# Sharing the first bf16 part of the gate tiles between the Scalar and Vector engines in the FFN's three-way split

A Trainium2 kernel in raw Bass, reviewed for correctness before it was run.

## The reference

~~~python
import numpy as np
import jax
import jax.numpy as jnp
def _softmax(x, axis=-1):
    return jax.nn.softmax(x, axis=axis)
def _gelu(x):
    return jax.nn.gelu(x, approximate=True)
def _silu(x):
    return jax.nn.silu(x)
def _sigmoid(x):
    return jax.nn.sigmoid(x)
def _layernorm(x, axis=-1, eps=1e-05):
    m = jnp.mean(x, axis=axis, keepdims=True)
    v = jnp.var(x, axis=axis, keepdims=True)
    return (x - m) / jnp.sqrt(v + eps)
def _scatter_add(tgt, idx, src, axis=0):
    return tgt.at[idx].add(src)
def _segment_sum(src, seg, n):
    return jax.ops.segment_sum(src, seg, n)
kernel_name = 'mk_seq_postln_d1_jaxref_r8_77414c'
def setup_inputs(seed: int=0):
    np.random.seed(seed)
    _w = jnp.asarray
    def _L0_attn_setup():
        import math
        import jax, jax.numpy as jnp
        import numpy as np
        EMBED_DIM = 128
        NUM_HEADS = 16
        HEAD_DIM = EMBED_DIM // NUM_HEADS
        def _xavier(key, fan_in, fan_out):
            lim = math.sqrt(6.0 / (fan_in + fan_out))
            return jax.random.uniform(key, (fan_out, fan_in), jnp.float32, -lim, lim)
        key = jax.random.key(seed)
        kx, kq, kk, kv, ko = jax.random.split(key, 5)
        B, L = (4, 256)
        x = jax.random.normal(kx, (B, L, EMBED_DIM), jnp.float32)
        return {'x': x, 'wq': _xavier(kq, EMBED_DIM, EMBED_DIM), 'bq': jnp.zeros((EMBED_DIM,), jnp.float32), 'wk': _xavier(kk, EMBED_DIM, EMBED_DIM), 'bk': jnp.zeros((EMBED_DIM,), jnp.float32), 'wv': _xavier(kv, EMBED_DIM, EMBED_DIM), 'bv': jnp.zeros((EMBED_DIM,), jnp.float32), 'wo': _xavier(ko, EMBED_DIM, EMBED_DIM), 'bo': jnp.zeros((EMBED_DIM,), jnp.float32)}
    _L0_attn_in = _L0_attn_setup()
    def _L0_ffn_setup():
        import jax, jax.numpy as jnp
        import numpy as np
        D_IN, D_HID = (128, 512)
        def _ternary(key, shape):
            return jax.random.randint(key, shape, -1, 2).astype(jnp.float32)
        def _tlin(x, w, s):
            return jnp.einsum('bsi,oi->bso', x, w) * s
        key = jax.random.key(seed)
        ks = jax.random.split(key, 12)
        inv = lambda fan: 1.0 / np.sqrt(fan).astype(np.float32)
        return {'x': jax.random.normal(ks[0], (4, 256, D_IN), dtype=jnp.float32), 'w1_w': _ternary(ks[1], (D_HID, D_IN)), 'w1_s': jax.random.uniform(ks[2], (D_HID,), dtype=jnp.float32) * inv(D_IN), 'w2_w': _ternary(ks[3], (D_HID, D_IN)), 'w2_s': jax.random.uniform(ks[4], (D_HID,), dtype=jnp.float32) * inv(D_IN), 'h1_w': _ternary(ks[5], (D_HID, D_HID)), 'h1_s': jax.random.uniform(ks[6], (D_HID,), dtype=jnp.float32) * inv(D_HID), 'h2_w': _ternary(ks[7], (D_HID, D_HID)), 'h2_s': jax.random.uniform(ks[8], (D_HID,), dtype=jnp.float32) * inv(D_HID), 'w3_w': _ternary(ks[9], (D_IN, D_HID)), 'w3_s': jax.random.uniform(ks[10], (D_IN,), dtype=jnp.float32) * inv(D_HID)}
    _L0_ffn_in = _L0_ffn_setup()
    _d = {'L0_attn_x': _L0_attn_in['x'], 'L0_attn_wq': _L0_attn_in['wq'], 'L0_attn_bq': _L0_attn_in['bq'], 'L0_attn_wk': _L0_attn_in['wk'], 'L0_attn_bk': _L0_attn_in['bk'], 'L0_attn_wv': _L0_attn_in['wv'], 'L0_attn_bv': _L0_attn_in['bv'], 'L0_attn_wo': _L0_attn_in['wo'], 'L0_attn_bo': _L0_attn_in['bo'], 'L0_ffn_w1_w': _L0_ffn_in['w1_w'], 'L0_ffn_w1_s': _L0_ffn_in['w1_s'], 'L0_ffn_w2_w': _L0_ffn_in['w2_w'], 'L0_ffn_w2_s': _L0_ffn_in['w2_s'], 'L0_ffn_h1_w': _L0_ffn_in['h1_w'], 'L0_ffn_h1_s': _L0_ffn_in['h1_s'], 'L0_ffn_h2_w': _L0_ffn_in['h2_w'], 'L0_ffn_h2_s': _L0_ffn_in['h2_s'], 'L0_ffn_w3_w': _L0_ffn_in['w3_w'], 'L0_ffn_w3_s': _L0_ffn_in['w3_s']}
    _x0 = _d['L0_attn_x']
    _d['L0_attn_x'] = jax.random.normal(jax.random.fold_in(jax.random.key(seed), 1), (2, 1024, 128), dtype=_x0.dtype)
    del _x0
    return _d
def reference(L0_attn_x, L0_attn_wq, L0_attn_bq, L0_attn_wk, L0_attn_bk, L0_attn_wv, L0_attn_bv, L0_attn_wo, L0_attn_bo, L0_ffn_w1_w, L0_ffn_w1_s, L0_ffn_w2_w, L0_ffn_w2_s, L0_ffn_h1_w, L0_ffn_h1_s, L0_ffn_h2_w, L0_ffn_h2_s, L0_ffn_w3_w, L0_ffn_w3_s):
    def _L0_attn_ref(x, wq, bq, wk, bk, wv, bv, wo, bo):
        import math
        import jax, jax.numpy as jnp
        import numpy as np
        EMBED_DIM = 128
        NUM_HEADS = 16
        HEAD_DIM = EMBED_DIM // NUM_HEADS
        def _xavier(key, fan_in, fan_out):
            lim = math.sqrt(6.0 / (fan_in + fan_out))
            return jax.random.uniform(key, (fan_out, fan_in), jnp.float32, -lim, lim)
        B, L, D = x.shape
        H, Dh = (NUM_HEADS, HEAD_DIM)
        def proj(w, b):
            return (jnp.einsum('bld,ed->ble', x, w) + b).reshape(B, L, H, Dh).transpose(0, 2, 1, 3)
        q, k, v = (proj(wq, bq), proj(wk, bk), proj(wv, bv))
        scale = 1.0 / math.sqrt(H)
        scores = jnp.einsum('bhqd,bhkd->bhqk', q, k) * scale
        attn = jax.nn.softmax(scores, axis=-1)
        out = jnp.einsum('bhqk,bhkd->bhqd', attn, v)
        out = out.transpose(0, 2, 1, 3).reshape(B, L, D)
        return jnp.einsum('bld,ed->ble', out, wo) + bo
    def _L0_ffn_ref(x, w1_w, w1_s, w2_w, w2_s, h1_w, h1_s, h2_w, h2_s, w3_w, w3_s):
        import jax, jax.numpy as jnp
        import numpy as np
        D_IN, D_HID = (128, 512)
        def _ternary(key, shape):
            return jax.random.randint(key, shape, -1, 2).astype(jnp.float32)
        def _tlin(x, w, s):
            return jnp.einsum('bsi,oi->bso', x, w) * s
        h = jax.nn.silu(_tlin(x, w1_w, w1_s)) * _tlin(x, w2_w, w2_s)
        h = jax.nn.gelu(_tlin(h, h1_w, h1_s), approximate=False)
        h = jax.nn.gelu(_tlin(h, h2_w, h2_s), approximate=False)
        return _tlin(h, w3_w, w3_s)
    x = L0_attn_x
    x = _layernorm(x + _L0_attn_ref(x, L0_attn_wq, L0_attn_bq, L0_attn_wk, L0_attn_bk, L0_attn_wv, L0_attn_bv, L0_attn_wo, L0_attn_bo), axis=-1)
    x = _layernorm(x + _L0_ffn_ref(x, L0_ffn_w1_w, L0_ffn_w1_s, L0_ffn_w2_w, L0_ffn_w2_s, L0_ffn_h1_w, L0_ffn_h1_s, L0_ffn_h2_w, L0_ffn_h2_s, L0_ffn_w3_w, L0_ffn_w3_s), axis=-1)
    return x
_drawn_inputs = setup_inputs
def setup_inputs(seed=0):
    import zlib
    import numpy as np
    out = dict(_drawn_inputs(seed))
    spreads = {'L0_attn_bq': (0.0, 0.8),
     'L0_attn_bk': (0.0, 0.8),
     'L0_attn_bv': (0.0, 0.1),
     'L0_attn_bo': (0.0, 0.1)}
    factors = {'L0_ffn_w1_w': 8.0,
     'L0_ffn_w1_s': 8.0,
     'L0_ffn_w2_w': 8.0,
     'L0_ffn_w2_s': 8.0,
     'L0_ffn_h1_w': 8.0,
     'L0_ffn_h1_s': 8.0,
     'L0_ffn_h2_w': 8.0,
     'L0_ffn_h2_s': 8.0,
     'L0_ffn_w3_w': 8.0,
     'L0_ffn_w3_s': 8.0}
    for name, (base, spread) in spreads.items():
        noise = np.random.default_rng([zlib.crc32(name.encode()), seed]).standard_normal(out[name].shape)
        drawn = base * np.exp(spread * noise) if base else spread * noise
        out[name] = jnp.asarray(drawn.astype(out[name].dtype))
    for name, factor in factors.items():
        out[name] = (out[name] * factor).astype(out[name].dtype)
    return out
~~~

## The kernel before

This version passed the check below.

Parts that the change does not touch are left out, as marked.

~~~python
from contextlib import ExitStack
import concourse.bass as bass
from concourse import mybir
ALU = mybir.AluOpType
ACT = mybir.ActivationFunctionType
AX = mybir.AxisListType
F32 = mybir.dt.float32
BF16 = mybir.dt.bfloat16
P = 128
B, L, D = 2, 1024, 128
H, DH = 16, 8
HID = 512
TOK = B * L
SCALE = 1.0 / H ** 0.5
EPS = 1e-5
C = 512
NC_ = TOK // C
HG = 4
NG = H // HG
G_ALL = B * NG
QC = L // C
U_ALL = G_ALL * QC
KT = L // P
PARTS = 3
ROWS = DH * PARTS * PARTS
MROWS = ROWS + PARTS
QT = C // P
TURNS = HG * QT
LEAD = 7
TSTEP = 5
PER = 4
STEPS = PER * KT
ITERS = U_ALL // PER
LOAD_INC = [16 * (PARTS + 1), 16 * PARTS]
STORE_INC = 16 * PARTS
MROW_INC = 16
MT = HID // P
TILES = C // P
ST_BANK = [0, 1, 7, 1]
MAX_BANK, PV_BANK, T_BANK = 2, 6, 7
JOB_BANKS = [0, 1, 6, 7]
WO_BANK, X1T_BANK, INEXACT_BANK = [2, 3, 6, 7], [5, 4, 6, 7], 4
GATE_BANK, GELU_BANK, W3_BANK = 0, 4, 0
SLICE = {"w1": 0, "w2": 1, "h1": 2, "h2": 2 + MT, "w3": 2 + 2 * MT}
SLICES = 3 + 2 * MT
WINDOWS = (2, 3, 4, 2)
FLAGGED = 8
ORDER = [("gate", 0), ("gate", 1), ("h1", 0), ("h1", 1), ("gate", 2), ("gate", 3)]
ORDER += [("h1", c) for c in (2, 3)] + [("h2", c) for c in range(NC_)]
RING = 4
MOVES = [(0, 0, 8), (1, 0, 6), (1, 6, 7), (1, 7, 8)]
MOVED = [16 * HG * NG, 16 * HG * (NG - 1), 16 * HG, 16 * HG]
PIECES = [(3, 0, 2), (3, 2, 4)]
DVE_JOBS = [0, 1, 2]
JOBS = [("k", 0), ("k", 1), ("q", 0), ("q", 1), ("k", 2), ("k", 3), ("q", 2), ("q", 3)]
def build(nc, xT, x, wqT, wkT, wvT, woT, bq, bk, bv, bo, w1T, w2T, h1T, h2T, w3T,
          w1s, w2s, h1s, h2s, w3s, k_dram, q_dram, den_dram, out):
    with ExitStack() as ctx:
        def sb(name, shape, dt=F32):
            return ctx.enter_context(nc.sbuf_tensor(name, shape, dt))
        def sem(name):
            return ctx.enter_context(nc.semaphore(name))
        xT_sb = sb("xT_sb", [P, TOK])
        xres = sb("xres", [P, TOK // P, D])
        wq_sb, wk_sb, wv_sb = (sb(f"w{n}_sb", [P, D]) for n in "qkv")
        wo_sb = wq_sb
        w_sb = sb("w_sb", [P, SLICES, HID])
        w_first = sb("w_first", [P, SLICES, HID], BF16)
        w_more = w_sb[:, :, :].rearrange("p n c -> p (n c)").bitcast(BF16)\
            .rearrange("p (n a c) -> p n a c", a=2, c=HID)
        w_left = sb("w_left", [P, HID])
        bq_sb, bk_sb = sb("bq_sb", [P, 1]), sb("bk_sb", [P, 1])
        bv_bc, bo_bc, s3_bc = (sb(n, [P, D]) for n in ("bv_bc", "bo_bc", "s3_bc"))
        s_sb = {n: sb(f"{n}_sb", [P, MT]) for n in ("w1s", "w2s", "h1s", "h2s")}
        ident, ident_bf = sb("ident", [P, P]), sb("ident_bf", [P, P], BF16)
        arena = [sb(f"arena{n}", [P, PARTS * MT * TOK], BF16) for n in range(2)]
        hid = [a[:, :].rearrange("p (i m t) -> p i m t", i=PARTS, m=MT) for a in arena]
        qk = arena[0][:, 0:4 * HG * L]
        qx = qk[:, 0:2 * HG * L].rearrange("p (s c h t) -> p s c h t", s=2, c=QC, h=HG)
        kx = qk[:, 2 * HG * L:4 * HG * L].rearrange("p (s h t) -> p s h t", s=2, h=HG)
        proj = arena[0][:, 4 * HG * L:].bitcast(F32).rearrange("p (n c) -> p n c", c=C)
        attn = arena[1][:, 0:2 * U_ALL * C].bitcast(F32).rearrange("p (u c) -> p u c", c=C)
        probs = arena[1][:, 2 * U_ALL * C:].bitcast(F32).rearrange("p (s h c) -> p s h c", s=2, h=HG)
        prt = sb("prt", [P, 2 * PARTS * TOK], BF16)
        part = {n: prt[:, a * PARTS * TOK:(a + 1) * PARTS * TOK].rearrange("p (i t) -> p i t", i=PARTS)
                for a, n in enumerate("qk")}
        den = prt[:, 0:2 * TOK].bitcast(F32)
        x1T = prt[:, 2 * TOK:5 * TOK].rearrange("p (i t) -> p i t", i=PARTS)
        gate = prt[:, 5 * TOK:6 * TOK].bitcast(F32).rearrange("p (s c) -> p s c", s=2)
        attn_c = xT_sb
        den_c = [sb(f"den_c{n}", [P, 16 * k]) for n, k in enumerate((8, 6, 1, 1))]
# ... lines 92 to 98 left out
        x1 = v_sb[:, :, :, :].rearrange("p g k e -> p (g k e)").rearrange("p (t d) -> p t d", d=D)
        hf = sb("hf", [P, RING, C])
        nonzero = hf[:, :, :].rearrange("p n c -> p (n c)").bitcast(BF16)\
            .rearrange("p (n c) -> p n c", c=HID)
        ones = sb("ones", [P, 1], BF16)
# ... lines 104 to 110 left out
        ps = ctx.enter_context(nc.psum_tensor("ps", [P, 8, C], F32))
        ps_t = ps[:, T_BANK, :].bitcast(BF16)[:, 0:P]
        in_x = [sem(f"in_x{c}") for c in range(NC_)]
        in_k, in_q, in_v = sem("in_k"), sem("in_q"), sem("in_v")
        in_bk, in_bq = sem("in_bk"), sem("in_bq")
# ... lines 116 to 129 left out
        k_out = [sem(f"k_out{b}") for b in range(B)]
        q_out = [sem(f"q_out{c}") for c in range(NC_)]
        rows_in = [[sem(f"rows_in{s}{c}") for c in range(QC)] for s in range(2)]
        v_staged = sem("v_staged")
        max_scores = sem("max_scores")
        max_taken = sem("max_taken")
        msplit_step = sem("msplit_step")
        max_split = sem("max_split")
        max_turned = sem("max_turned")
        max_copied = sem("max_copied")
        mrow_in = [sem(f"mrow_in{s}") for s in range(2)]
        scores = sem("scores")
        exp_done = sem("exp_done")
        pv_done = sem("pv_done")
        unit_out = sem("unit_out")
        moved = [sem(f"moved{n}") for n in range(len(MOVES))]
        den_in = [sem(f"den_in{n}") for n in range(len(MOVES))]
        den_ready = sem("den_ready")
        den_out = sem("den_out")
        den_back = [sem(f"den_back{n}") for n in range(len(MOVES))]
        xres_ready = sem("xres_ready")
        in_w = sem("in_w")
        w_step = sem("w_step")
        flagged = sem("flagged")
        counted = sem("counted")
        inexact_set = sem("inexact_set")
        chunk_normed = sem("chunk_normed")
        wo_done = sem("wo_done")
        z_step = sem("z_step")
        z_ready = sem("z_ready")
        stats_ready = sem("stats_ready")
        var_ready = sem("var_ready")
        pow_step = sem("pow_step")
        rstd_ready = sem("rstd_ready")
        x1_ready = sem("x1_ready")
        x1_turned = sem("x1_turned")
        x1_split = sem("x1_split")
        x1T_ready = sem("x1T_ready")
        tile_mm = sem("tile_mm")
        tile_act = sem("tile_act")
        gated = sem("gated")
        part1 = sem("part1")
        left1 = sem("left1")
        part2 = sem("part2")
        hid_ready = sem("hid_ready")
        last_step = sem("last_step")
        last_ready = sem("last_ready")
        w3_done = sem("w3_done")
        out_ready = sem("out_ready")
        out_in = sem("out_in")
        block = ctx.enter_context(nc.Block())
        @block.sync
        def _(sp):
            xT_c = xT.rearrange("p (c t) -> c p t", c=NC_)
            sp.dma_start(xT_sb[:, 0:C], xT_c[0]).then_inc(in_x[0], 16)
            sp.dma_start(bk_sb[:], bk).then_inc(in_bk, 16)
            sp.dma_start(xT_sb[:, C:2 * C], xT_c[1]).then_inc(in_x[1], 16)
            sp.dma_start(bq_sb[:], bq).then_inc(in_bq, 16)
            sp.dma_start(wv_sb[:], wvT).then_inc(in_v, 16)
            for c in range(2, NC_):
                sp.dma_start(xT_sb[:, c * C:(c + 1) * C], xT_c[c]).then_inc(in_x[c], 16)
            sp.dma_start(bv_bc[:], bv.partition_broadcast(P)).then_inc(in_v, 16)
            def store_k(b, i):
                sp.dma_start(k_dram[i, :, b * NG:(b + 1) * NG].rearrange("d g h t -> (g h) d t"),
                             part["k"][:, i, b * L:(b + 1) * L]).then_inc(k_out[b], 16)
            def store_q(c, i):
                b, qc = c // QC, c % QC
                sp.dma_start(q_dram[i, :, qc, b * NG:(b + 1) * NG].rearrange("d g h t -> (g h) d t"),
                             part["q"][:, i, c * C:(c + 1) * C]).then_inc(q_out[c], 16)
            def load_k(g, slot):
                src = k_dram[:, :, bass.ds(g, 1)].rearrange("j d o h t -> o (j d) (h t)")
                sp.dma_start(kx[0:ROWS, slot].rearrange("r h t -> r (h t)"),
                             src.broadcast_to([PARTS, PARTS * DH, HG * L])).then_inc(rows_in[slot][0], 16)
            def load_q(g, slot, qc):
                for i in range(PARTS):
                    r = slice(DH * PARTS * i, DH * PARTS * (i + 1))
                    src = q_dram[i, :, qc, bass.ds(g, 1)].rearrange("d o h t -> o d (h t)")
                    sp.dma_start(qx[r, slot, qc].rearrange("r h t -> r (h t)"),
                                 src.broadcast_to([PARTS, DH, HG * C])).then_inc(rows_in[slot][qc], 16)
            def load_rows(g, slot):
                load_k(g, slot)
                load_q(g, slot, 0)
# ... lines 212 to 218 left out
            for i in range(PARTS):
                if i == 0:
                    sp.wait_ge(split_act, 2)
                else:
                    sp.wait_ge(split_dve, 4 + i)
                store_k(0, i)
            for i in range(PARTS):
                if i == 0:
                    sp.wait_ge(split_act, 3)
                else:
                    sp.wait_ge(split_dve, 7 + i)
                store_q(0, i)
# ... lines 231 to 282 left out
            def spread(n):
                b, u0, u1 = MOVES[n]
                sp.wait_ge(den_ready, n + 1)
                g0, g1 = u0 // QC, (u1 + QC - 1) // QC
                t0, t1 = (0, L) if u1 - u0 >= QC else (u0 % QC * C, u0 % QC * C + C)
                dram = den_dram[b, :, g0:g1, t0:t1]
                sp.dma_start(dram, den_c[n][:, :]).then_inc(den_out, 16)
# ... lines 290 to 320 left out
            def store(n, c, t0, t1):
                sp.wait_ge(out_ready, n + 1)
                at = bass.ds(c * TILES + t0, t1 - t0)
                sp.dma_start(out_t[:, at, :], xres[:, at, :]).then_inc(out_in, 16)
            with sp.Fori(0, NC_ - 1) as c:
                store(c, c, 0, TILES)
            for n, (c, t0, t1) in enumerate(PIECES):
                store(n + NC_ - 1, c, t0, t1)
            sp.wait_ge(out_in, 16 * (NC_ - 1 + len(PIECES)))
        @block.scalar
        def _(act):
# ... lines 332 to 338 left out
            for n, (name, c) in enumerate(JOBS):
# ... lines 340 to 342 left out
                nc.scalar.activation(proj[:, n, :], ps[:, JOB_BANKS[n % 4], :], ACT.Identity,
                                     bias=(bq_sb if name == "q" else bk_sb)[:, 0:1]).then_inc(proj_ready, 1)
                act.wait_ge(proj_ready, n + 1)
                nc.scalar.activation(part[name][:, 0, c * C:(c + 1) * C], proj[:, n, :],
# ... lines 347 to 356 left out
            def units(i, last):
                for k in range(STEPS):
                    if not (last and k == STEPS - 1):
                        exps(i, k + 1, (0, 1, 2))
                    if k % KT == KT - 1:
                        act.wait_ge(pv_done, i * STEPS + k + 1)
                        nc.scalar.activation(attn_flat[:, bass.ds(i * (PER * C) + k // KT * C, C)],
                                             ps[:, PV_BANK, :], ACT.Copy).then_inc(unit_out, 1)
                    if not (last and k == STEPS - 1):
                        exps(i, k + 1, (3,))
                    if k % KT == TSTEP and not (last and k // KT == PER - 1):
                        copy_max(i, k // KT + 1)
            copy_max(0, 0)
            exps(0, 0)
            with act.Fori(0, ITERS - 1) as i:
                units(i, False)
            units(ITERS - 1, True)
            def first(order, name, c, m):
                at = order * MT + m
                act.wait_ge(tile_mm, at + 1)
                if name == "gate":
                    if c > 0 or m >= 2:
                        act.wait_ge(gated, c * MT + m - 1)
                    nc.scalar.activation(gate[:, m % 2, :], ps[:, GATE_BANK + 2 * (m % 2), :], ACT.Silu,
                                         scale=s_sb["w1s"][:, m:m + 1]).then_inc(tile_act, 1)
                else:
                    act.wait_ge(hid_ready, at - RING + 1)
                    nc.scalar.activation(hf[:, m % RING, :], ps[:, GELU_BANK + m % 2, :], ACT.Gelu,
                                         scale=s_sb[name + "s"][:, m:m + 1]).then_inc(tile_act, 1)
            def second(order, name, c, m):
                if name == "gate":
                    act.wait_ge(gated, c * MT + m + 1)
                else:
                    act.wait_ge(tile_act, order * MT + m + 1)
                nc.scalar.activation(hid[name == "h1"][:, 0, m, bass.ds(c * C, C)], hf[:, m % RING, :],
                                     ACT.Copy).then_inc(part1, 1)
            def third(order, name, c, m):
                act.wait_ge(left1, order * MT + m + 1)
                nc.scalar.activation(hid[name == "h1"][:, 1, m, bass.ds(c * C, C)], hf[:, m % RING, :],
                                     ACT.Copy).then_inc(part2, 1)
            def steps(tiles, arena_from=None):
                for n in range(len(tiles) + 2):
                    if n < len(tiles):
                        if n == arena_from:
                            for k in range(len(MOVES)):
                                act.wait_ge(moved[k], MOVED[k])
                                act.wait_ge(den_in[k], 64)
                        first(*tiles[n])
                    if 0 <= n - 1 < len(tiles):
                        second(*tiles[n - 1])
                    if n >= 2:
                        third(*tiles[n - 2])
                    if n + 1 < len(tiles) and tiles[n + 1][1] != tiles[n][1]:
                        warm(ACT.Silu if tiles[n + 1][1] == "gate" else ACT.Gelu)
            warm(ACT.Silu)
            act.wait_ge(in_ffn, 80)
            steps([(order, name, c, m) for order, (name, c) in enumerate(ORDER[0:6]) for m in range(MT)],
                  ORDER.index(("h1", 0)) * MT)
            warm(ACT.Gelu)
            with act.Fori(2, NC_) as c:
                steps([(c + 4, "h1", c, m) for m in range(MT)])
            with act.Fori(0, NC_ - 1) as c:
                steps([(c + 8, "h2", c, m) for m in range(MT)])
            last = (len(ORDER) - 1, "h2", NC_ - 1)
            for m in range(MT):
                first(*last, m)
                second(*last, m)
                if m > 0:
                    third(*last, m - 1)
        @block.gpsimd
        def _(pool):
            nc.gpsimd.memset(zeros[:], 0.0).then_inc(zeros_set, 1)
            nc.gpsimd.memset(ones[:], 1.0).then_inc(ones_set, 1)
            none = zeros[:, 0:1].broadcast_to([P, C])
            def split(n, steps, done):
                name, c = JOBS[n]
                at = slice(c * C, (c + 1) * C)
                pool.wait_ge(split_act, n + 1)
                nc.gpsimd.tensor_tensor(proj[:, n, :], proj[:, n, :], part[name][:, 0, at],
                                        ALU.subtract).then_inc(steps, 1)
                pool.wait_ge(steps, done + 1)
                nc.gpsimd.tensor_tensor(part[name][:, 1, at], proj[:, n, :], none, ALU.add).then_inc(steps, 1)
                pool.wait_ge(steps, done + 2)
                nc.gpsimd.tensor_tensor(part[name][:, 2, at], proj[:, n, :], part[name][:, 1, at],
                                        ALU.subtract).then_inc(steps, 1)
            nc.gpsimd.memset(ident[:], 1.0).then_inc(ident_ready, 1)
            pool.wait_ge(ident_ready, 1)
            nc.gpsimd.affine_select(out=ident[:], in_=ident[:], compare_op=ALU.is_equal, fill=0.0, base=0,
# ... lines 445 to 480 left out
            split(7, split_pool, 9)
            pool.wait_ge(v_ready, NC_)
            def split_w(n):
                w, first, second, third = w_sb[:, n, :], w_first[:, n, :], w_more[:, n, 0, :], w_more[:, n, 1, :]
# ... lines 485 to 508 left out
            def third_x1(c):
                pool.wait_ge(x1_split, 3 * c + 3)
                nc.gpsimd.tensor_tensor(x1T[:, 2, c * C:(c + 1) * C], xr[:, c % 2, :],
                                        x1T[:, 1, c * C:(c + 1) * C], ALU.subtract).then_inc(x1T_ready, 1)
            def thirds(order, name, c, tiles=MT):
                dst = hid[name == "h1"]
                for m in range(tiles):
                    pool.wait_ge(part2, order * MT + m + 1)
                    nc.gpsimd.tensor_tensor(dst[:, 2, m, bass.ds(c * C, C)], hf[:, m % RING, :],
                                            dst[:, 1, m, bass.ds(c * C, C)], ALU.subtract)\
                      .then_inc(hid_ready, 1)
# ... lines 520 to 532 left out
            for c in (0, 1):
                third_x1(c)
            thirds(0, "gate", 0)
            thirds(1, "gate", 1)
            for c in (2, 3):
                rstds(c, c % 2, TILES)
# ... lines 539 to 541 left out
            thirds(3, "h1", 1)
            thirds(4, "gate", 2)
            thirds(5, "gate", 3)
            with pool.Fori(2, NC_) as c:
                thirds(c + 4, "h1", c)
            thirds(8, "h2", 0)
            for c in range(1, NC_):
                thirds(c + 8, "h2", c, MT if c < NC_ - 1 else MT - 1)
                rstds(c + (NC_ - 1), (c - 1) % 2, TILES)
            for n, (c, t0, t1) in enumerate(PIECES):
                rstds(n + 2 * NC_ - 1, 1 - n, t1 - t0)
        @block.vector
        def _(dve):
            nc.vector.memset(kx[64:MROWS, 0, :, :], 1.0).then_inc(rows_set[0], 1)
            def split(n):
                name, c = JOBS[n]
                at = slice(c * C, (c + 1) * C)
                done = 3 * DVE_JOBS.index(n)
                dve.wait_ge(split_act, n + 1)
                nc.vector.tensor_tensor(proj[:, n, :], proj[:, n, :], part[name][:, 0, at],
                                        ALU.subtract).then_inc(split_dve, 1)
                dve.wait_ge(split_dve, done + 1)
                nc.vector.tensor_copy(part[name][:, 1, at], proj[:, n, :]).then_inc(split_dve, 1)
                dve.wait_ge(split_dve, done + 2)
                nc.vector.tensor_tensor(part[name][:, 2, at], proj[:, n, :], part[name][:, 1, at],
                                        ALU.subtract).then_inc(split_dve, 1)
            for n in DVE_JOBS:
                split(n)
            dve.wait_ge(in_v, 32)
            for c in range(NC_):
                dve.wait_ge(v_proj, c + 1)
                b, k0 = c // (NC_ // B), (c % (NC_ // B)) * TILES
                nc.vector.tensor_tensor(
                    v_sb[:, b * NG:(b + 1) * NG, k0:k0 + TILES, :],
                    ps[:, MAX_BANK + c, :].rearrange("p (t g e) -> p g t e", t=TILES, g=NG),
# ... lines 577 to 579 left out
            def turn(i, t):
                dve.wait_ge(max_scores, i * (PER * TURNS) + t + 1)
                if t % TURNS == 0 and t >= 2 * TURNS:
                    dve.wait_ge(max_split, i * PER + t // TURNS - 1)
                bank = MAX_BANK + 2 * (t % 2)
                nc.vector.tensor_reduce(negmax[:, t // TURNS % 2, t % TURNS:t % TURNS + 1],
                                        ps[:, bank:bank + 2, :], AX.XY, ALU.max, negate=True)\
                  .then_inc(max_taken, 1)
# ... lines 588 to 593 left out
            def invert(n):
                dve.wait_ge(den_in[n], 64)
                nc.vector.reciprocal(den_c[n][:], den_c[n][:]).then_inc(den_ready, 1)
            def norm(c):
                if c == 0:
# ... lines 599 to 606 left out
                at = slice(c * C, (c + 1) * C)
                nc.vector.tensor_tensor(attn_c[:, at], attn_c[:, at], den[:, at], ALU.mult)\
                  .then_inc(chunk_normed, 1)
            def flag(n0, n1):
                dve.wait_ge(w_step, 4 * n1)
                nc.vector.tensor_scalar(nonzero[:, 0:n1 - n0, :], w_more[:, n0:n1, 0, :], 0.0, None,
                                        ALU.not_equal).then_inc(flagged, 1)
            def statistics(n, slot, psum, add, scaled=False):
                tiles = add.shape[1]
                zc = z[:, slot, 0:tiles]
                psum = psum.rearrange("p (t d) -> p t d", t=tiles)
                if scaled:
                    nc.vector.tensor_tensor(zc, psum, s3_bc[:, :].unsqueeze(1).broadcast_to([P, tiles, D]),
                                            ALU.mult).then_inc(z_step, 1)
                    dve.wait_ge(z_step, n - (NC_ - 1))
                nc.vector.tensor_tensor(zc, zc if scaled else psum, add, ALU.add).then_inc(z_ready, 1)
                dve.wait_ge(z_ready, n + 1)
                for t in range(tiles):
                    ins = nc.vector.bn_stats(stats[:, t, :], zc[:, t, :])
                ins.then_inc(stats_ready, 1)
                dve.wait_ge(stats_ready, n + 1)
                for t in range(tiles):
                    ins = nc.vector.bn_aggr(mv[:, slot, t, :], stats[:, t, :])
                ins.then_inc(var_ready, 1)
            def normalize(n, slot, dst):
                dve.wait_ge(rstd_ready, n + 1)
                for t in range(dst.shape[1]):
                    ins = nc.vector.tensor_scalar(dst[:, t, :], z[:, slot, t, :], mv[:, slot, t, 0:1],
                                                  rstd[:, slot, t:t + 1], ALU.subtract, ALU.mult)
                return ins
            def first_stats(c):
                dve.wait_ge(wo_done, c + 1)
                if c == 0:
                    dve.wait_ge(xres_ready, 1)
                if c >= 2:
                    dve.wait_ge(x1T_ready, c - 1)
                statistics(c, c % 2, ps[:, WO_BANK[c], :], xres[:, c * TILES:(c + 1) * TILES, :])
            def first_apply(c):
                if c == 0:
                    dve.wait_ge(v_staged, G_ALL)
                normalize(c, c % 2, x1[:, c * TILES:(c + 1) * TILES, :]).then_inc(x1_ready, 1)
            def split_x1(c):
                at = slice(c * C, (c + 1) * C)
                bank = ps[:, X1T_BANK[c], :]
                dve.wait_ge(x1_turned, c + 1)
                nc.vector.tensor_copy(x1T[:, 0, at], bank).then_inc(x1_split, 1)
                dve.wait_ge(x1_split, 3 * c + 1)
                nc.vector.tensor_tensor(xr[:, c % 2, :], bank, x1T[:, 0, at], ALU.subtract)\
                  .then_inc(x1_split, 1)
                dve.wait_ge(x1_split, 3 * c + 2)
                nc.vector.tensor_copy(x1T[:, 1, at], xr[:, c % 2, :]).then_inc(x1_split, 1)
            def gate_tile(order, c, m):
                at = order * MT + m
                dve.wait_ge(tile_act, at + 1)
                if order > 0:
                    dve.wait_ge(hid_ready, at - RING + 1)
                nc.vector.scalar_tensor_tensor(
                    out=hf[:, m % RING, :], in0=ps[:, GATE_BANK + 2 * (m % 2) + 1, :],
                    scalar=s_sb["w2s"][:, m:m + 1], in1=gate[:, m % 2, :],
                    op0=ALU.mult, op1=ALU.mult).then_inc(gated, 1)
            def leave(order, name, c, m):
                dve.wait_ge(part1, order * MT + m + 1)
                nc.vector.tensor_tensor(hf[:, m % RING, :], hf[:, m % RING, :],
                                        hid[name == "h1"][:, 0, m, bass.ds(c * C, C)], ALU.subtract)\
                  .then_inc(left1, 1)
            def steps(chunks, between={}):
                tiles = [(order, name, c, m) for order, name, c in chunks for m in range(MT)]
                for n in range(len(tiles) + 1):
                    if n < len(tiles):
                        order, name, c, m = tiles[n]
                        if name == "gate":
                            gate_tile(order, c, m)
                    if n > 0:
                        leave(*tiles[n - 1])
                    if n in between:
                        between[n]()
            for k in range(STEPS):
                for t in (TURNS + LEAD + 2 * k, TURNS + LEAD + 2 * k + 1):
                    if t < PER * TURNS:
                        turn(ITERS - 1, t)
                if k == KT:
                    invert(0)
            norm(0)
            norm(1)
            flag(0, FLAGGED)
            first_stats(0)
            invert(1)
            first_apply(0)
            dve.wait_ge(counted, 1)
            flag(FLAGGED, SLICES)
            first_stats(1)
            dve.wait_ge(counted, 2)
            nc.vector.tensor_reduce(any_more[:], ps[0:1, INEXACT_BANK, :], AX.X, ALU.max)\
              .then_inc(flagged, 1)
            dve.wait_ge(flagged, 3)
            nc.vector.tensor_scalar(inexact[:], any_more[:], 0.0, None, ALU.is_gt).then_inc(inexact_set, 1)
            first_apply(1)
            split_x1(0)
            invert(2)
            split_x1(1)
            dve.wait_ge(in_ffn, 80)
            steps([(0, "gate", 0), (1, "gate", 1)], {MT: lambda: invert(3), MT + 2: lambda: norm(2)})
            norm(3)
            first_stats(2)
# ... lines 711 to 715 left out
            split_x1(3)
            steps([(3, "h1", 1), (4, "gate", 2), (5, "gate", 3)])
            with dve.Fori(2, NC_) as c:
                steps([(c + 4, "h1", c)])
            pieces = [(c, 0, TILES, W3_BANK + (c + 1) % 2, c % 2) for c in range(NC_ - 1)]
            pieces += [(c, t0, t1, W3_BANK + 2 + n, 1 - n) for n, (c, t0, t1) in enumerate(PIECES)]
            def last_stats(n):
                c, t0, t1, bank, slot = pieces[n]
                dve.wait_ge(w3_done, n + 1)
                statistics(n + NC_, slot, ps[:, bank, 0:(t1 - t0) * P],
                           x1[:, c * TILES + t0:c * TILES + t1, :], True)
            def last_apply(n):
                c, t0, t1, bank, slot = pieces[n]
                normalize(n + NC_, slot, xres[:, c * TILES + t0:c * TILES + t1, :]).then_inc(out_ready, 1)
            steps([(8, "h2", 0)])
            for c in (1, 2):
# ... lines 732 to 734 left out
            steps([(11, "h2", 3)])
            at = slice((NC_ - 1) * C, NC_ * C)
            dve.wait_ge(left1, len(ORDER) * MT)
            nc.vector.tensor_copy(hid[0][:, 1, MT - 1, at], hf[:, (MT - 1) % RING, :]).then_inc(last_step, 1)
            dve.wait_ge(last_step, 1)
            nc.vector.tensor_tensor(hid[0][:, 2, MT - 1, at], hf[:, (MT - 1) % RING, :],
                                    hid[0][:, 1, MT - 1, at], ALU.subtract).then_inc(last_ready, 1)
            last_stats(2)
            last_stats(3)
# ... lines 744 to 749 left out
        def _(pe):
            for n, (name, c) in enumerate(JOBS):
# ... lines 752 to 756 left out
                if n >= 4:
                    pe.wait_ge(proj_ready, n - 3)
                nc.tensor.matmul(ps[:, JOB_BANKS[n % 4], :], (wq_sb if name == "q" else wk_sb)[:],
                                 xT_sb[:, c * C:(c + 1) * C], start=True, stop=True).then_inc(job_done, 1)
                if n == 3:
                    pe.wait_ge(in_v, 32)
                    for c in range(NC_):
                        pe.wait_ge(in_x[c], 16)
                        for t in range(TILES):
# ... lines 766 to 788 left out
            def score(i, k, h, last=False):
                w, kt = k // KT, k % KT
                slot, qc = w // QC % 2, w % QC
                if k > 0 or h == 3:
                    pe.wait_ge(exp_done, i * (STEPS * HG) + k * HG + (1 - HG, 0, 3 - HG, 2)[h])
                if h == 2 and kt == TSTEP + 2 and not (last and w == PER - 1):
                    pe.wait_ge(max_copied, i * PER + w + 2)
                if kt == 0 and h == 0:
                    pe.wait_ge(mrow_in[w % 2], i * (PER // 2 * MROW_INC) + (w // 2 + 1) * MROW_INC)
                nc.tensor.matmul(ps[:, ST_BANK[h], :], kx[0:MROWS, slot, h, kt * P:(kt + 1) * P],
                                 qx[0:MROWS, slot, qc, h, :], start=True, stop=True)\
                  .then_inc(scores, 1)
            def product(i, k):
                w, kt = k // KT, k % KT
                if kt == 0 and w % QC == 0:
                    pe.wait_ge(v_staged, i * (PER // QC) + w // QC + 1)
                pe.wait_ge(exp_done, i * (STEPS * HG) + k * HG + HG)
# ... lines 806 to 809 left out
                ins.then_inc(pv_done, 1)
            pe.wait_ge(v_ready, NC_)
            def busy(n):
                for _ in range(n):
                    nc.tensor.matmul(ps[:, PV_BANK, :], part["k"][:, 0, 0:P], part["k"][:, 0, 0:C],
                                     start=True, stop=True)
            for t in range(TURNS + LEAD):
# ... lines 817 to 820 left out
                if t == TURNS + 2:
                    pe.wait_ge(proj_ready, len(JOBS))
                    pe.wait_ge(ident_ready, 3)
                    turn_max(0, 0)
# ... lines 825 to 852 left out
            def count(n0, n1):
                pe.wait_ge(flagged, 1 if n0 == 0 else 2)
                for n in range(n0, n1):
                    ins = nc.tensor.matmul(ps[0:1, INEXACT_BANK, :], ones[:], nonzero[:, n - n0, :],
                                           start=(n == 0), stop=(n == SLICES - 1))
                ins.then_inc(counted, 1)
            BEHIND = {STEPS - 9: (out_proj, 0), STEPS - 8: (out_proj, 1),
                      STEPS - 7: (count, 0, FLAGGED), STEPS - 5: (count, FLAGGED, SLICES),
                      STEPS - 4: (turn_x1, 0), STEPS - 2: (turn_x1, 1)}
            def units(i, last):
                for k in range(STEPS):
                    more = not (last and k == STEPS - 1)
                    t = TURNS + LEAD + 2 * k
                    end = PER * TURNS if last else 2 * PER * TURNS
                    for h in (0, 1, 2):
                        if more:
# ... lines 869 to 876 left out
                    if t + 1 < end:
                        turn(i, t + 1, 0)
                        turn(i, t + 1, 1)
                    if k % KT == TSTEP and not (last and k // KT == PER - 1):
                        turn_max(i, k // KT + 1)
                    if last and k in BEHIND:
                        stage, *of = BEHIND[k]
                        stage(*of)
# ... lines 885 to 889 left out
            def product_sum(dst, ks, operands):
                def product(a, j, k, start, stop):
                    stationary, moving = operands(a, j, k)
                    return nc.tensor.matmul(dst, stationary, moving, start=start, stop=stop)
                for k in range(ks):
                    for j in range(PARTS):
                        if (k, j) != (ks - 1, PARTS - 1):
                            product(0, j, k, k + j == 0, False)
                with pe.If(more_parts > 0):
                    for a in range(1, PARTS):
                        for k in range(ks):
                            for j in range(PARTS):
                                product(a, j, k, False, False)
                return product(0, PARTS - 1, ks - 1, False, True)
            def weight(a, n, cols):
                return w_first[:, n, cols] if a == 0 else w_more[:, n, a - 1, cols]
            def gate_tile(c, m):
# ... lines 907 to 912 left out
                ins.then_inc(tile_mm, 1)
            def gelu_tile(order, name, c, m):
                cols, src = slice(m * P, (m + 1) * P), hid[name == "h2"]
                pe.wait_ge(tile_act, order * MT + m - 1)
                product_sum(ps[:, GELU_BANK + m % 2, :], MT,
                            lambda a, j, k: (weight(a, SLICE[name] + k, cols), src[:, j, k, bass.ds(c * C, C)]))\
# ... lines 919 to 942 left out
            def w3_products(c, bank, t0, t1):
                pe.wait_ge(hid_ready, min((c + 9) * MT, len(ORDER) * MT - 1))
                for t in range(t0, t1):
                    at = slice(c * C + t * P, c * C + (t + 1) * P)
# ... lines 947 to 959 left out
def kernel(L0_attn_x, L0_attn_wq, L0_attn_bq, L0_attn_wk, L0_attn_bk, L0_attn_wv, L0_attn_bv,
# ... lines 961 to 983 left out
    args = {n: nc.dram_tensor(f"in_{n}", a.shape, F32, kind="ExternalInput").ap() for n, a in arrays.items()}
    k_dram = nc.dram_tensor("parts_k", (PARTS, DH, G_ALL, HG, L), BF16, kind="Internal").ap()
    q_dram = nc.dram_tensor("parts_q", (PARTS, DH, QC, G_ALL, HG, C), BF16, kind="Internal").ap()
    den_dram = nc.dram_tensor("den", (B, HG, NG, L), F32, kind="Internal").ap()
    out = nc.dram_tensor("out", (TOK, D), F32, kind="ExternalOutput").ap()
# ... lines 989 to 992 left out
~~~

## The change

Each hidden tile is split into three bf16 parts so that the FFN matmuls keep near-fp32 accuracy, and until now the Scalar engine made the first part of every tile. The change gives the odd gate tiles' first part to the Vector engine, inside `leave`, right before its own subtraction. A new semaphore `part1_dve` orders that copy before the subtraction. `act_parts` recomputes how many first parts the Scalar engine has made at each point, so that the other waits on `part1` still match.

~~~diff
--- before.py
+++ after.py
@@ -47,8 +47,14 @@
 FLAGGED = 8
 ORDER = [("gate", 0), ("gate", 1), ("h1", 0), ("h1", 1), ("gate", 2), ("gate", 3)]
 ORDER += [("h1", c) for c in (2, 3)] + [("h2", c) for c in range(NC_)]
 RING = 4
+def act_parts(order, name, m):
+    if name == "gate":
+        before = sum(n == "gate" for n, _ in ORDER[0:order])
+        return order * MT + m + 1 - before * (MT // 2) - (m + 1) // 2
+    before = NC_ if not isinstance(order, int) else sum(n == "gate" for n, _ in ORDER[0:order])
+    return order * MT + (m + 1 - before * (MT // 2))
 MOVES = [(0, 0, 8), (1, 0, 6), (1, 6, 7), (1, 7, 8)]
 MOVED = [16 * HG * NG, 16 * HG * (NG - 1), 16 * HG, 16 * HG]
 PIECES = [(3, 0, 2), (3, 2, 4)]
 DVE_JOBS = [0, 1, 2]
@@ -168,8 +174,9 @@
         tile_mm = sem("tile_mm")
         tile_act = sem("tile_act")
         gated = sem("gated")
         part1 = sem("part1")
+        part1_dve = sem("part1_dve")
         left1 = sem("left1")
         part2 = sem("part2")
         hid_ready = sem("hid_ready")
         last_step = sem("last_step")
@@ -401,9 +408,9 @@
                             for k in range(len(MOVES)):
                                 act.wait_ge(moved[k], MOVED[k])
                                 act.wait_ge(den_in[k], 64)
                         first(*tiles[n])
-                    if 0 <= n - 1 < len(tiles):
+                    if 0 <= n - 1 < len(tiles) and not (tiles[n - 1][1] == "gate" and tiles[n - 1][3] % 2):
                         second(*tiles[n - 1])
                     if n >= 2:
                         third(*tiles[n - 2])
                     if n + 1 < len(tiles) and tiles[n + 1][1] != tiles[n][1]:
@@ -664,9 +671,15 @@
                     out=hf[:, m % RING, :], in0=ps[:, GATE_BANK + 2 * (m % 2) + 1, :],
                     scalar=s_sb["w2s"][:, m:m + 1], in1=gate[:, m % 2, :],
                     op0=ALU.mult, op1=ALU.mult).then_inc(gated, 1)
             def leave(order, name, c, m):
-                dve.wait_ge(part1, order * MT + m + 1)
+                if name == "gate" and m % 2:
+                    made = sum(n == "gate" for n, _ in ORDER[0:order]) * (MT // 2) + m // 2 + 1
+                    nc.vector.tensor_copy(hid[0][:, 0, m, c * C:(c + 1) * C], hf[:, m % RING, :])\
+                      .then_inc(part1_dve, 1)
+                    dve.wait_ge(part1_dve, made)
+                else:
+                    dve.wait_ge(part1, act_parts(order, name, m))
                 nc.vector.tensor_tensor(hf[:, m % RING, :], hf[:, m % RING, :],
                                         hid[name == "h1"][:, 0, m, bass.ds(c * C, C)], ALU.subtract)\
                   .then_inc(left1, 1)
             def steps(chunks, between={}):
~~~

## The check

The check is the build for the chip, then a run in the instruction-level simulator with its race detector on. The run must end, and the outputs must be finite and agree with the reference within bounds. The ways it can end:

A. it passes
B. a data race: two accesses to the same memory (SBUF, PSUM or DRAM) that nothing orders, a PSUM bank conflict among them
C. a semaphore race: a wait that different increments can meet, or an increment or clear that is not ordered with a wait and can change what the wait sees
D. deadlock or hang: instructions wait on each other for ever, whether the build finds the cycle, the simulator stops, or the run times out
E. NaN or inf turns up in an output or on the way
F. wrong values: finite, but they differ from the reference by more than the check allows
G. a read of memory that was never written or still holds another tile's data, or an access out of bounds
H. the build refuses the kernel: no space, an operand or instruction that the hardware rules do not allow, or a check of the builder such as low-precision accumulation
I. the chip stops the program with an error

## The review, before the run

**`part1` counts.** ACT now skips `second` for odd gate tiles, so each gate chunk adds 2 increments and each other chunk adds 4.
- Gate, order 0: m=0 gives 1, and m=2 gives 3-1=2. Order 1, m=0: 5-2=3.
- h1, order 2: 8+1-4=5. Order 3: 9.
- Gate, order 4: 17-4=13, and 2+2+4+4 increments came before. Order 5: 21-6=15.
- In the `Fori`, order is not an int, so `before` is 4. At c=2: 24+1-8=17, after 16 increments.
- h2, order 8: 25, after 24. All match, and only ACT increments `part1`.

**`part1_dve` counts.** `made` is 1,2 for order 0, then 3,4, then 5,6 for order 4 and 7,8 for order 5. DVE issues the copies in that order and is the only incrementer.

**Deadlock.** An odd `leave` waits only on DVE's own copy, so one dependency on ACT has gone. ACT's `third` still waits on `left1`, which is incremented for every tile. No cycle appears.

**`hid[0]` part 0.** It overlays `qx`. PE's scores and the loads into `qx` precede `tile_mm`, which leads to `tile_act`, on which DVE waits before the tile. Downstream, the chain copy → `part1_dve` → `left1` → `part2` → `hid_ready` covers the new writer.

**`hf` ring reuse.** `gate_tile` and ACT's `first` wait for `hid_ready` at `at - RING + 1`. That follows every access to the slot's previous tile, the new copy included.

**Dtypes and numerics.** The fp32 to bf16 copy is the operation DVE already uses in `split`. Shapes match.

**The copy's input.** This place deserves the least trust. For an odd tile the new line is
`nc.vector.tensor_copy(hid[0][:, 0, m, c * C:(c + 1) * C], hf[:, m % RING, :])`.
It reads the `hf` slot that DVE's own `scalar_tensor_tensor` wrote in `gate_tile`, whose completion is `gated`. Before the change the first reader was ACT, behind `act.wait_ge(gated, c * MT + m + 1)`, and DVE then waited for `part1`. The odd branch has neither wait. Its only wait, on `part1_dve`, comes after the copy.

Does another wait imply the producer's completion? Take order 0, m=1, whose product brings `gated` to 2. DVE then runs:
- `leave` of m=0, waiting for `part1` ≥ 1. ACT's `second` for m=0 needed only `gated` ≥ 1.
- `gate_tile` of m=2, waiting for `tile_act` ≥ 3. ACT's `first` for m=2 waited for `gated` ≥ c*MT+m-1 = 1. Order 0 has no `hid_ready` wait.
- the copy.

Nothing in that chain proves `gated` ≥ 2. The last tile of a `steps` call is weaker still. For m=3 of order 1 only `leave` of m=2 stands between, and its `part1` wait proves the product of m=2, not m=3. In later chunks `hid_ready` at `at - RING + 1` only reaches four tiles back.

Program order on DVE is not a substitute. The Trainium skill's Vector engine page says the drain between Vector instructions does not make a same-engine read-after-write safe, and wants a semaphore. It reports that on silicon one intervening op also removed the staleness, so the chip may often give right values here.

The kernel itself waits in such cases: `dve.wait_ge(split_dve, done + 1)`, `dve.wait_ge(z_ready, n + 1)` and `dve.wait_ge(left1, len(ORDER) * MT)` before the final copy. ACT's `second` waits for its own `tile_act` even with another `first` between. A detector that orders accesses by semaphores will therefore see a write and a read of `hf[:, 1, :]` with nothing between them. A `dve.wait_ge(gated, c * MT + m + 1)` before the copy would close it.

Chances: A 9%, B 83%, C 2%, D 2%, E 1%, F 1%, G 1%, H 1%, I 0%.

Forecast: B

## The result

The version failed with a data race.

~~~text
RaceCondition: Single-core race (core 0)
READ(hf) without proper synchronization with prior op WRITE(hf) which is DVE instruction #313, but this READ is only synchronized with DVE instructions through #312.
Prior Instruction I-2622 : DVE TensorScalarPtr wait:S[tile_act]>=2 out=[dt.float32@hf_set+512:[[2048, 128], [1, 512]]] in=[dt.float32@ps_set+1536:[[4096, 128], [1, 512]], dt.float32@w2s_sb_set+1:[[4, 128], [1, 1]], dt.float32@prt_set+5632:[[6144, 128], [1, 512]]] op0=AluOpType.mult reverse0=False op1=AluOpType.mult reverse1=False apply_transpose=False is_tensor_scalar_addr=False is_scalar_tensor_tensor=True is_tensor_tensor_scan=False negate_second_output=False  update:S[gated]++1
Current Instruction I-2627 : DVE TensorCopy out=[dt.bfloat16@arena0_set+2048:[[24576, 128], [1, 512]]] in=[dt.float32@hf_set+512:[[2048, 128], [1, 512]]]  update:S[part1_dve]++1
~~~

## The repair

A later version passed the same check. Against the failing version:

~~~diff
--- before.py
+++ after.py
@@ -668,18 +668,19 @@
                 if order > 0:
                     dve.wait_ge(hid_ready, at - RING + 1)
                 nc.vector.scalar_tensor_tensor(
                     out=hf[:, m % RING, :], in0=ps[:, GATE_BANK + 2 * (m % 2) + 1, :],
                     scalar=s_sb["w2s"][:, m:m + 1], in1=gate[:, m % 2, :],
                     op0=ALU.mult, op1=ALU.mult).then_inc(gated, 1)
             def leave(order, name, c, m):
                 if name == "gate" and m % 2:
                     made = sum(n == "gate" for n, _ in ORDER[0:order]) * (MT // 2) + m // 2 + 1
+                    dve.wait_ge(gated, c * MT + m + 1)
                     nc.vector.tensor_copy(hid[0][:, 0, m, c * C:(c + 1) * C], hf[:, m % RING, :])\
                       .then_inc(part1_dve, 1)
                     dve.wait_ge(part1_dve, made)
                 else:
                     dve.wait_ge(part1, act_parts(order, name, m))
                 nc.vector.tensor_tensor(hf[:, m % RING, :], hf[:, m % RING, :],
                                         hid[name == "h1"][:, 0, m, bass.ds(c * C, C)], ALU.subtract)\
                   .then_inc(left1, 1)
             def steps(chunks, between={}):
~~~

## Why

**The fault.** In `leave`, the first instruction of the new branch for odd gate tiles is `nc.vector.tensor_copy(hid[0][:, 0, m, c * C:(c + 1) * C], hf[:, m % RING, :])`. No wait in that branch stands before it. The `hf` slot it reads is written by the `scalar_tensor_tensor` in `gate_tile`, on the same engine. That instruction's completion is counted in `gated`.

Before the change, `leave` began with `dve.wait_ge(part1, order * MT + m + 1)`. For a gate tile, ACT's `second` increments `part1` only after `act.wait_ge(gated, c * MT + m + 1)`. The old wait therefore also proved to DVE that its own product was complete. Moving the copy to DVE removed that round trip, and nothing replaced it. The new wait, `dve.wait_ge(part1_dve, made)`, comes after the copy, so it orders the subtraction and what follows, and not the copy.

**The message, counted out.** The prior instruction waits for `S[tile_act]>=2`, so `at` is 1. That is order 0, chunk 0, `m` = 1.
- Its output `hf_set+512` is ring slot 1.
- Its PSUM input `ps_set+1536` is bank 3, which is `GATE_BANK + 2 * (m % 2) + 1`.
- The copy's output `arena0_set+2048` is `hid[0]`, part 0, `m` = 1, `c` = 0.
- The copy's input is the same `hf_set+512`.

On DVE the code order is the product of `m` = 0, the product of `m` = 1, `leave` of `m` = 0, the product of `m` = 2, then the copy for `m` = 1.
- `leave` of `m` = 0 waits for `part1` at 1, and ACT's `second` for that tile needed `gated` at 1.
- The product of `m` = 2 waits for `tile_act` at 3, and ACT's `first` for that tile needed `gated` at `c * MT + m - 1`, again 1.

So DVE can conclude that the product of `m` = 0 is done, and nothing about `m` = 1. The message says the same: the write is #313, and the read is ordered only through #312. In code order the product of `m` = 0 comes directly before that of `m` = 1, which fits these two numbers.

**The repair.** One line is added before the copy: `dve.wait_ge(gated, c * MT + m + 1)`. Only DVE increments `gated`, once per gate tile, in the order of chunks 0 to 3. The value is therefore reached exactly when this tile's product completes. It is the value ACT already used in `second`, and it restores the dependency that was lost. This is a cure: the copy cannot start until its input has been written. It cannot hang, because the awaited product precedes the wait on the same engine. The repaired version passed.

The rest of the change needed no repair. `act_parts`, the `part1_dve` counts and the skip in ACT's `steps` stand unaltered in the version that passed.

**Not settled.** The run reported one race, at the first odd tile. That the copies for the other odd gate tiles would be reported too follows from the same code but was not run. The evidence also does not show whether the failing version's subtraction, which reads the same slot behind `part1_dve`, would have been reported.

## On a chip

The Trainium skill's Vector engine page says that the drain between Vector instructions does not make a same-engine read-after-write safe, and it measured stale reads between consecutive instructions. It also measured that one intervening Vector instruction removed them, and here the code always puts at least the previous tile's subtraction between product and copy, so harm on a chip is possible in principle but not shown. No run on a chip is given.

## The review in hindsight

The review forecast B and named the line and the buffer that the tool reported, and the wait that was missing. The deciding step was to ask "Does another wait imply the producer's completion?" and to work it out for order 0, `m` = 1. It found that `part1` at 1 and `tile_act` at 3 each prove only `gated` ≥ 1, where 2 was needed. That is the message's "only synchronized with DVE instructions through #312" in semaphore terms.

It also refused program order as a substitute and pointed to the kernel's own habit, such as `dve.wait_ge(split_dve, done + 1)`. The wait it proposed, `dve.wait_ge(gated, c * MT + m + 1)`, is the line of the repair. Its counts for `part1` and `part1_dve` are borne out by the repaired version, which keeps them and passes. No real flaw shows.

## What to carry to other kernels

When work moves from one engine to another, list everything the old cross-engine wait proved, including that the waiting engine's own earlier write was complete. If the consumer now sits with the producer on the Vector engine, it still needs a wait that proves the producer's completion, such as one on the producer's semaphore, or an explicit drain, because program order on the Vector engine does not order a read after a write. Check that the new wait stands before the first read of the buffer, and that its value counts that very write and not an earlier one.
